# Ordering of the prefetched mixture weights in the Vector engine's set-up for the top-2 mixture phase

A Trainium2 kernel in raw Bass, reviewed for correctness before it was run.

## The reference

~~~python
import numpy as np
import jax
import jax.numpy as jnp
def _softmax(x, axis=-1):
    return jax.nn.softmax(x, axis=axis)
def _gelu(x):
    return jax.nn.gelu(x, approximate=True)
def _silu(x):
    return jax.nn.silu(x)
def _sigmoid(x):
    return jax.nn.sigmoid(x)
def _layernorm(x, axis=-1, eps=1e-05):
    m = jnp.mean(x, axis=axis, keepdims=True)
    v = jnp.var(x, axis=axis, keepdims=True)
    return (x - m) / jnp.sqrt(v + eps)
def _scatter_add(tgt, idx, src, axis=0):
    return tgt.at[idx].add(src)
def _segment_sum(src, seg, n):
    return jax.ops.segment_sum(src, seg, n)
kernel_name = 'mk_metaformer_d2_conv_nchw128_r2_36a2cf'
def setup_inputs(seed: int=0):
    np.random.seed(seed)
    _w = jnp.asarray
    def _rec_inputs():
        import jax
        import jax.numpy as jnp
        _gk = jax.random.key(seed)
        x = -0.000125 + 0.9999 * jax.random.normal(jax.random.fold_in(_gk, 1), (4, 64, 128, 128), jnp.float32)
        return x
    x = _rec_inputs()
    def _L0_conv_setup():
        import jax, jax.numpy as jnp
        import numpy as np
        C = 64
        B, H, W = (4, 128, 128)
        def haar_dwt(x):
            b_, c_, h_, w_ = x.shape
            xr = x.reshape(b_, c_, h_ // 2, 2, w_ // 2, 2)
            a = xr[:, :, :, 0, :, 0]
            b = xr[:, :, :, 0, :, 1]
            c = xr[:, :, :, 1, :, 0]
            d = xr[:, :, :, 1, :, 1]
            ll = (a + b + c + d) * 0.5
            lh = (a + b - c - d) * 0.5
            hl = (a - b + c - d) * 0.5
            hh = (a - b - c + d) * 0.5
            return (ll, lh, hl, hh)
        def haar_idwt(ll, lh, hl, hh):
            a = (ll + lh + hl + hh) * 0.5
            b = (ll + lh - hl - hh) * 0.5
            c = (ll - lh + hl - hh) * 0.5
            d = (ll - lh - hl + hh) * 0.5
            b_, c_, h2, w2 = ll.shape
            out = jnp.stack([jnp.stack([a, b], axis=-1), jnp.stack([c, d], axis=-1)], axis=-2)
            out = out.transpose(0, 1, 2, 4, 3, 5)
            return out.reshape(b_, c_, 2 * h2, 2 * w2)
        key = jax.random.key(seed)
        kx, = jax.random.split(key, 1)
        x = jax.random.normal(kx, (B, C, H, W), dtype=jnp.float32)
        s_ll = jnp.ones((C,), jnp.float32)
        s_lh = jnp.full((C,), 0.5, jnp.float32)
        s_hl = jnp.full((C,), 0.5, jnp.float32)
        s_hh = jnp.zeros((C,), jnp.float32)
        w1 = np.zeros((C, 4 * C), np.float32)
        w2 = np.zeros((4 * C, C), np.float32)
        idx = np.arange(C)
        for j in range(4):
            w1[idx, idx + j * C] = 0.5
            w2[idx + j * C, idx] = 0.5
        return {'x': x, 's_ll': s_ll, 's_lh': s_lh, 's_hl': s_hl, 's_hh': s_hh, 'w1': jnp.asarray(w1), 'b1': jnp.zeros((C,), jnp.float32), 'w2': jnp.asarray(w2), 'b2': jnp.zeros((4 * C,), jnp.float32)}
    _L0_conv_all = _L0_conv_setup()
    _L0_conv_in = {k: v for k, v in _L0_conv_all.items() if k in ('s_ll', 's_lh', 's_hl', 's_hh', 'w1', 'b1', 'w2', 'b2')}
    del _L0_conv_all
    def _L0_ffn_setup():
        import jax, jax.numpy as jnp
        import numpy as np
        B, S, D, E, H, O, K = (256, 1024, 64, 32, 256, 64, 8)
        key = jax.random.key(seed)
        k0, k1, k2, k3 = jax.random.split(key, 4)
        x = jax.random.normal(k0, (B, S, D), dtype=jnp.float32)
        gate_w = jax.random.normal(k1, (E, D), dtype=jnp.float32) * (1.0 / np.sqrt(D))
        gate_b = jnp.zeros((E,), dtype=jnp.float32)
        weight1 = jax.random.uniform(k2, (E, D + 1, H), dtype=jnp.float32, minval=-1.0, maxval=1.0) * (1.0 / np.sqrt(D + 1))
        weight2 = jax.random.uniform(k3, (E, H + 1, O), dtype=jnp.float32, minval=-1.0, maxval=1.0) * (1.0 / np.sqrt(H + 1))
        return {'x': x, 'gate_w': gate_w, 'gate_b': gate_b, 'weight1': weight1, 'weight2': weight2}
    _L0_ffn_all = _L0_ffn_setup()
    _L0_ffn_in = {k: v for k, v in _L0_ffn_all.items() if k in ('gate_w', 'gate_b', 'weight1', 'weight2')}
    del _L0_ffn_all
    def _L1_conv_setup():
        import jax, jax.numpy as jnp
        import numpy as np
        from jax import lax
        C = 64
        KS = 9
        PAD = KS // 2
        def _conv1d(r, w):
            return lax.conv_general_dilated(r, w, window_strides=(1,), padding=[(PAD, PAD)], dimension_numbers=('NCH', 'OIH', 'NCH'))
        def _pass_once(x, w, vertical, reverse):
            if not vertical:
                x = jnp.transpose(x, (0, 1, 3, 2))
            if reverse:
                x = jnp.flip(x, axis=2)
            xs = jnp.moveaxis(x, 2, 0)
            def step(carry, xi):
                y = xi + jax.nn.relu(_conv1d(carry, w))
                return (y, y)
            _, ys = lax.scan(step, xs[0], xs[1:])
            out = jnp.concatenate([xs[:1], ys], axis=0)
            out = jnp.moveaxis(out, 0, 2)
            if reverse:
                out = jnp.flip(out, axis=2)
            if not vertical:
                out = jnp.transpose(out, (0, 1, 3, 2))
            return out
        key = jax.random.key(seed)
        kx, k1, k2, k3, k4 = jax.random.split(key, 5)
        B, H, W = (8, 64, 128)
        std = (1.0 / (C * KS)) ** 0.5
        x = jax.random.normal(kx, (B, C, H, W), dtype=jnp.float32)
        w_ud = jax.random.normal(k1, (C, C, KS), dtype=jnp.float32) * std
        w_du = jax.random.normal(k2, (C, C, KS), dtype=jnp.float32) * std
        w_lr = jax.random.normal(k3, (C, C, KS), dtype=jnp.float32) * std
        w_rl = jax.random.normal(k4, (C, C, KS), dtype=jnp.float32) * std
        return {'x': x, 'w_ud': w_ud, 'w_du': w_du, 'w_lr': w_lr, 'w_rl': w_rl}
    _L1_conv_all = _L1_conv_setup()
    _L1_conv_in = {k: v for k, v in _L1_conv_all.items() if k in ('w_ud', 'w_du', 'w_lr', 'w_rl')}
    del _L1_conv_all
    def _L1_ffn_setup():
        import jax, jax.numpy as jnp
        import numpy as np
        B, N, D, C, E, K = (8, 4096, 64, 64, 8, 2)
        key = jax.random.key(seed)
        k0, k1, k2 = jax.random.split(key, 3)
        x = jax.random.normal(k0, (B, N, D), dtype=jnp.float32)
        router_w = jax.random.normal(k1, (D, E), dtype=jnp.float32) * 0.05
        router_b = jnp.zeros((E,), dtype=jnp.float32)
        expert_w = jax.random.normal(k2, (E, D, C), dtype=jnp.float32) * (1.0 / np.sqrt(D))
        expert_b = jnp.zeros((E, C), dtype=jnp.float32)
        return {'x': x, 'router_w': router_w, 'router_b': router_b, 'expert_w': expert_w, 'expert_b': expert_b}
    _L1_ffn_all = _L1_ffn_setup()
    _L1_ffn_in = {k: v for k, v in _L1_ffn_all.items() if k in ('router_w', 'router_b', 'expert_w', 'expert_b')}
    del _L1_ffn_all
    return {'x': x, 'L0_conv_s_ll': _L0_conv_in['s_ll'], 'L0_conv_s_lh': _L0_conv_in['s_lh'], 'L0_conv_s_hl': _L0_conv_in['s_hl'], 'L0_conv_s_hh': _L0_conv_in['s_hh'], 'L0_conv_w1': _L0_conv_in['w1'], 'L0_conv_b1': _L0_conv_in['b1'], 'L0_conv_w2': _L0_conv_in['w2'], 'L0_conv_b2': _L0_conv_in['b2'], 'L0_ffn_gate_w': _L0_ffn_in['gate_w'], 'L0_ffn_gate_b': _L0_ffn_in['gate_b'], 'L0_ffn_weight1': _L0_ffn_in['weight1'], 'L0_ffn_weight2': _L0_ffn_in['weight2'], 'L1_conv_w_ud': _L1_conv_in['w_ud'], 'L1_conv_w_du': _L1_conv_in['w_du'], 'L1_conv_w_lr': _L1_conv_in['w_lr'], 'L1_conv_w_rl': _L1_conv_in['w_rl'], 'L1_ffn_router_w': _L1_ffn_in['router_w'], 'L1_ffn_router_b': _L1_ffn_in['router_b'], 'L1_ffn_expert_w': _L1_ffn_in['expert_w'], 'L1_ffn_expert_b': _L1_ffn_in['expert_b']}
def reference(x, L0_conv_s_ll, L0_conv_s_lh, L0_conv_s_hl, L0_conv_s_hh, L0_conv_w1, L0_conv_b1, L0_conv_w2, L0_conv_b2, L0_ffn_gate_w, L0_ffn_gate_b, L0_ffn_weight1, L0_ffn_weight2, L1_conv_w_ud, L1_conv_w_du, L1_conv_w_lr, L1_conv_w_rl, L1_ffn_router_w, L1_ffn_router_b, L1_ffn_expert_w, L1_ffn_expert_b):
    import jax
    import jax.numpy as jnp
    def _L0_conv_ref(x, s_ll, s_lh, s_hl, s_hh, w1, b1, w2, b2):
        import jax, jax.numpy as jnp
        import numpy as np
        C = 64
        B, H, W = (4, 128, 128)
        def haar_dwt(x):
            b_, c_, h_, w_ = x.shape
            xr = x.reshape(b_, c_, h_ // 2, 2, w_ // 2, 2)
            a = xr[:, :, :, 0, :, 0]
            b = xr[:, :, :, 0, :, 1]
            c = xr[:, :, :, 1, :, 0]
            d = xr[:, :, :, 1, :, 1]
            ll = (a + b + c + d) * 0.5
            lh = (a + b - c - d) * 0.5
            hl = (a - b + c - d) * 0.5
            hh = (a - b - c + d) * 0.5
            return (ll, lh, hl, hh)
        def haar_idwt(ll, lh, hl, hh):
            a = (ll + lh + hl + hh) * 0.5
            b = (ll + lh - hl - hh) * 0.5
            c = (ll - lh + hl - hh) * 0.5
            d = (ll - lh - hl + hh) * 0.5
            b_, c_, h2, w2 = ll.shape
            out = jnp.stack([jnp.stack([a, b], axis=-1), jnp.stack([c, d], axis=-1)], axis=-2)
            out = out.transpose(0, 1, 2, 4, 3, 5)
            return out.reshape(b_, c_, 2 * h2, 2 * w2)
        orig_dtype = x.dtype
        xf = x.astype(jnp.float32)
        ll, lh, hl, hh = haar_dwt(xf)
        ll = ll * jnp.exp(s_ll)[None, :, None, None]
        lh = lh * jnp.exp(s_lh)[None, :, None, None]
        hl = hl * jnp.exp(s_hl)[None, :, None, None]
        hh = hh * jnp.exp(s_hh)[None, :, None, None]
        subbands = jnp.concatenate([ll, lh, hl, hh], axis=1)
        low_proj = jnp.einsum('bchw,oc->bohw', subbands, w1) + b1[None, :, None, None]
        restored = jnp.einsum('bchw,oc->bohw', low_proj, w2) + b2[None, :, None, None]
        ll_r, lh_r, hl_r, hh_r = jnp.split(restored, 4, axis=1)
        rec = haar_idwt(ll_r, lh_r, hl_r, hh_r)
        return rec.astype(orig_dtype)
    def _L0_ffn_ref(x, gate_w, gate_b, weight1, weight2):
        import jax, jax.numpy as jnp
        import numpy as np
        B, S, D, E, H, O, K = (256, 1024, 64, 32, 256, 64, 8)
        Bn, Sn, Dn = x.shape
        logits = jnp.einsum('bsd,ed->bse', x, gate_w) + gate_b
        probs = jax.nn.softmax(logits, axis=1)
        vals, idx = jax.lax.top_k(probs.transpose(0, 2, 1), K)
        topv = vals.transpose(0, 2, 1)
        topi = idx.transpose(0, 2, 1)
        flat_idx = topi.reshape(Bn, K * E)
        gathered = jnp.take_along_axis(x, flat_idx[:, :, None], axis=1)
        gathered = gathered.reshape(Bn, K, E, Dn)
        pooled = jnp.einsum('bked,bke->bed', gathered, topv)
        ones = jnp.ones((E, Bn, 1), dtype=x.dtype)
        h = jnp.concatenate([pooled.transpose(1, 0, 2), ones], axis=-1)
        h = jax.nn.gelu(jnp.einsum('ebd,edh->ebh', h, weight1), approximate=False)
        h = jnp.concatenate([h, ones], axis=-1)
        out = jnp.einsum('ebh,eho->ebo', h, weight2)
        out = out.transpose(1, 0, 2)
        weighted = jnp.einsum('beo,bke->bkeo', out, topv).reshape(Bn, K * E, O)
        outputs = jnp.zeros((Bn, Sn, O), dtype=x.dtype)
        outputs = outputs.at[jnp.arange(Bn)[:, None], flat_idx].add(weighted)
        return outputs
    def _L1_conv_ref(x, w_ud, w_du, w_lr, w_rl):
        import jax, jax.numpy as jnp
        import numpy as np
        from jax import lax
        C = 64
        KS = 9
        PAD = KS // 2
        def _conv1d(r, w):
            return lax.conv_general_dilated(r, w, window_strides=(1,), padding=[(PAD, PAD)], dimension_numbers=('NCH', 'OIH', 'NCH'))
        def _pass_once(x, w, vertical, reverse):
            if not vertical:
                x = jnp.transpose(x, (0, 1, 3, 2))
            if reverse:
                x = jnp.flip(x, axis=2)
            xs = jnp.moveaxis(x, 2, 0)
            def step(carry, xi):
                y = xi + jax.nn.relu(_conv1d(carry, w))
                return (y, y)
            _, ys = lax.scan(step, xs[0], xs[1:])
            out = jnp.concatenate([xs[:1], ys], axis=0)
            out = jnp.moveaxis(out, 0, 2)
            if reverse:
                out = jnp.flip(out, axis=2)
            if not vertical:
                out = jnp.transpose(out, (0, 1, 3, 2))
            return out
        x = _pass_once(x, w_ud, vertical=True, reverse=False)
        x = _pass_once(x, w_du, vertical=True, reverse=True)
        x = _pass_once(x, w_lr, vertical=False, reverse=False)
        x = _pass_once(x, w_rl, vertical=False, reverse=True)
        return x
    def _L1_ffn_ref(x, router_w, router_b, expert_w, expert_b):
        import jax, jax.numpy as jnp
        import numpy as np
        B, N, D, C, E, K = (8, 4096, 64, 64, 8, 2)
        router_probs = jax.nn.softmax(x @ router_w + router_b, axis=-1)
        top_p, top_i = jax.lax.top_k(router_probs, K)
        top_p = top_p / jnp.sum(top_p, axis=-1, keepdims=True)
        expert_out = jnp.einsum('bnd,edc->bnec', x, expert_w) + expert_b
        gathered = jnp.take_along_axis(expert_out, top_i[..., None], axis=2)
        return jnp.einsum('bnk,bnkc->bnc', top_p, gathered)
    def _gn(v, G=32, eps=1e-05):
        B_, C_, H_, W_ = v.shape
        g = v.reshape(B_, G, C_ // G, H_, W_)
        m = jnp.mean(g, axis=(2, 3, 4), keepdims=True)
        s = jnp.var(g, axis=(2, 3, 4), keepdims=True)
        return ((g - m) / jnp.sqrt(s + eps)).reshape(v.shape)
    def _ln_c(v, eps=1e-06):
        m = jnp.mean(v, axis=1, keepdims=True)
        s = jnp.var(v, axis=1, keepdims=True)
        return (v - m) / jnp.sqrt(s + eps)
    def _ln_t(v, eps=1e-05):
        m = jnp.mean(v, axis=-1, keepdims=True)
        s = jnp.var(v, axis=-1, keepdims=True)
        return (v - m) / jnp.sqrt(s + eps)
    def _to_tokens(v):
        B_, C_, H_, W_ = v.shape
        return v.reshape(B_, C_, H_ * W_).transpose(0, 2, 1)
    def _from_tokens(t, like):
        B_, C_, H_, W_ = like.shape
        return t.transpose(0, 2, 1).reshape(B_, C_, H_, W_)
    x = x + _L0_conv_ref(_ln_c(x), L0_conv_s_ll, L0_conv_s_lh, L0_conv_s_hl, L0_conv_s_hh, L0_conv_w1, L0_conv_b1, L0_conv_w2, L0_conv_b2)
    t = _to_tokens(x)
    t = t + _L0_ffn_ref(_ln_t(t), L0_ffn_gate_w, L0_ffn_gate_b, L0_ffn_weight1, L0_ffn_weight2)
    x = _from_tokens(t, x)
    x = x + _L1_conv_ref(_ln_c(x), L1_conv_w_ud, L1_conv_w_du, L1_conv_w_lr, L1_conv_w_rl)
    t = _to_tokens(x)
    t = t + _L1_ffn_ref(_ln_t(t), L1_ffn_router_w, L1_ffn_router_b, L1_ffn_expert_w, L1_ffn_expert_b)
    x = _from_tokens(t, x)
    return x
_drawn_inputs = setup_inputs
def setup_inputs(seed=0):
    import zlib
    import numpy as np
    out = dict(_drawn_inputs(seed))
    spreads = {'L0_conv_s_ll': (1.0, 0.2),
     'L0_conv_s_lh': (0.5, 0.6),
     'L0_conv_s_hl': (0.5, 0.6),
     'L0_conv_s_hh': (0.0, 0.8),
     'L0_conv_b1': (0.0, 0.467),
     'L0_conv_b2': (0.0, 0.1),
     'L0_ffn_gate_b': (0.0, 0.8),
     'L1_ffn_router_b': (0.0, 0.1),
     'L1_ffn_expert_b': (0.0, 0.8)}
    factors = {'L0_ffn_gate_w': 8.0, 'L0_ffn_weight1': 8.0, 'L0_ffn_weight2': 8.0}
    for name, (base, spread) in spreads.items():
        noise = np.random.default_rng([zlib.crc32(name.encode()), seed]).standard_normal(out[name].shape)
        drawn = base * np.exp(spread * noise) if base else spread * noise
        out[name] = jnp.asarray(drawn.astype(out[name].dtype))
    for name, factor in factors.items():
        out[name] = (out[name] * factor).astype(out[name].dtype)
    return out
~~~

## The kernel before

This version failed with a data race:

~~~text
RaceCondition: Single-core race (core 0)
READ(g_rt) without proper synchronization with prior op WRITE(g_rt) that updates g_mix_loaded to 32, but this READ only waited on g_mix_loaded >= 0. The prior op is SDMA packets on HWDGE queue of SP (qSPDynamicHW) engines 0,1,2,3,4,5,6,7,8,9,10,11,12,13,14,15 (#416 on engine 0).
Prior Instruction I-5253 :  SP DMACopy out=[dt.float32@g_rt_set:[[16, 64], [1, 8]]] in=[dt.float32@in_L1_ffn_router_w_set:[[8, 64], [1, 8]]] queue=qSPDynamicHW mode=Copy oob_is_err=True cce_op=AluOpType.bypass single_packet=False ant_dge_precooked=False  update:S[g_mix_loaded]+=16
Current Instruction I-7681 : DVE TensorCopy out=[dt.float32@tm_rx_set+128:[[144, 128], [1, 16]]] in=[dt.float32@g_rt_set:[[16, 128], [1, 16]]] 
~~~

Parts that the change does not touch are left out, as marked.

~~~python
import numpy as np
import concourse.bass as bass
from concourse import mybir
from contextlib import ExitStack
F32 = mybir.dt.float32
F32R = mybir.dt.float32r
BF16 = mybir.dt.bfloat16
U32 = mybir.dt.uint32
ACT = mybir.ActivationFunctionType
ALU = mybir.AluOpType
AXX = mybir.AxisListType.X
P = 128
B, C, H, W = 4, 64, 128, 128
HP, WP = H // 2, W // 2
JR = 4
N = JR * W
NG = HP // JR
CHUNKS = NG * B
SLOT = B * HP * WP
TOK = HP * W
E0, HID, K0 = 32, 256, 8
E1 = 8
TAPS = 9
ND = 5
PAD = 8
SENTINEL = 2.0
EPS_C, EPS_T = 1e-6, 1e-5
# ... lines 28 to 44 left out
LN_EXP_SET = 6
# ... lines 46 to 60 left out
class Mem:
    def __init__(self, nc, ctx, phase):
        self.nc, self.ctx, self.phase = nc, ctx, phase
    def sb(self, name, shape, dt=F32):
        return self.ctx.enter_context(self.nc.sbuf_tensor(f"{self.phase}_{name}", shape, dt))
    def ps(self, name, shape=(P, 512), dt=F32):
        return self.ctx.enter_context(self.nc.psum_tensor(f"{self.phase}_{name}", list(shape), dt))
    def sem(self, name):
        return self.ctx.enter_context(self.nc.semaphore(f"{self.phase}_{name}"))
    def sems(self, name, n):
        return [self.sem(f"{name}{i}") for i in range(n)]
MIX_LOADS = 2 + 12 + 1 + 2
def load_mixture(sp, g, a):
    def load(dst, src):
        sp.dma_start(dst, src, allow_slow_non_contiguous=True).then_inc(g.mix_loaded, 16)
    for h in range(2):
        load(g.wexp[h * C:h * C + C], a["expert_w"][h:E1:2].rearrange("p d c -> d p c"))
# ... lines 78 to 94 left out
def setup_block0(nc, g, a):
    with ExitStack() as ctx:
# ... lines 97 to 113 left out
        NL = 2 * 8 + 1 + 4 + 1
        with nc.Block() as block:
# ... lines 116 to 139 left out
            def _(dve):
# ... lines 141 to 169 left out
                T = psT[:, 0:4 * C].rearrange("p (j o) -> p j o", j=4)
# ... lines 171 to 201 left out
def wavelet_mixer(nc, g, a):
    U = 8
    S_VAR, S_LOW, S_REC, S_TOK, S_TVAR = 1, 2, 3, 4, 5
    AHEAD = 2
    LAG = S_TVAR + 1
# ... lines 207 to 615 left out
def apply_and_first_scan(nc, g, a):
    LINES = 2 * JR
    BEHIND = LINES + 2
    SWITCH = NG // 2
# ... lines 620 to 938 left out
def top2_mixture(nc, g, a, y_out):
    G2 = 2 * E1
    BLOCKS = 6
    ROWS = BLOCKS * G2
    TILES = N // P
    TW = P + G2
    GR = 2 * TILES * 2
    EP = E1 // 2
    UNITS = 2 * EP
    PAIRS = CHUNKS // 2
    NEVER = -1.0e30
    LINKS, POOL_LINKS = 10, 5
    ND_SEM = 4 * 16
    with ExitStack() as ctx:
# ... lines 953 to 964 left out
        Z = [[m.sb(f"Z{i}{h}", [P, N]) for h in range(2)] for i in range(2)]
        xh, xl, Cmr = m.sb("xh", [P, N], F32R), m.sb("xl", [P, N], F32R), m.sb("Cmr", [P, P], F32R)
        sqt = m.sb("sqt", [P, 4, C])
        V, LV = (m.sb(n, [P, GR]) for n in ("V", "LV"))
        R = [m.sb(f"R{u}", [P, GR]) for u in range(2)]
        L0, L, EX, A_, F1, F2 = (m.sb(n, [P, GR, E1]) for n in ("L0", "L", "EX", "A", "F1", "F2"))
        m1, total = m.sb("m1", [P, GR]), m.sb("total", [P, GR])
        GG = m.sb("GG", [P, 2, 2 * TILES, G2])
# ... lines 973 to 998 left out
        with nc.Block() as block:
# ... lines 1000 to 1037 left out
                    for i in range(2):
                        load_x2(0, u, i)
                steps(sp, step, tail=1)
                for i in range(2):
                    sp.wait_ge(y_st[i], 16 * 2 * PAIRS)
            @block.tensor
            def _(pe):
                pe.wait_ge(prep_done, 1)
                def centre(k, u, i):
                    n = (2 * k + u) * 2 + i
                    wait(pe, s["xparts"], n + 1)
                    wait(pe, s["readA"], n)
                    pe.matmul(bankA[:], Cmr[:], xh[:], start=True, stop=False)
                    pe.matmul(bankA[:], Cmr[:], xl[:], start=False, stop=True).then_inc(s["centred"], 1)
                def tiles(k, u, i):
                    n = (2 * k + u) * 2 + i
                    wait(pe, s["xcs"], n + 1)
                    wait(pe, s["readB"], n)
                    wait(pe, s["gcopied"], n - 5)
                    for bank, t0, done in ((bankB, 2, "tiledB"), (bankA, 0, "tiledA")):
                        for t in range(2):
                            at = (t0 + t) * P
                            last = pe.matmul(bank[:, t * TW:t * TW + TW], nS[u][i][:, at:at + P], rx[:],
                                             start=True, stop=True)
                        last.then_inc(s[done], 1)
                def turn_gates(k, u, i, read):
                    wait(pe, s["gates"], 2 * k + u + 1)
                    wait(pe, s["gcopied"], (2 * k + u) * 2 + i)
                    wait(pe, s["readB"], read)
                    for t in range(TILES):
                        last = pe.transpose(bankB[0:ROWS, t * P:t * P + P],
                                            gp[u][:, i * TILES + t].rearrange("p a l e -> p (a l e)").bitcast(F32),
                                            rx[:, 0:P])
                    last.then_inc(s["turned"], 1)
                def broadcast(k, u, q):
                    i, ep = divmod(q, EP)
                    t = 2 * k + u
                    if ep == 0:
                        wait(pe, s["gcopied"], 2 * t + i + 1)
                    for h in range(2):
                        wait(pe, s["z"], (t * UNITS + q - 2) * 2 + h + 1)
                        at = h * E1 + 2 * ep
                        pe.matmul(pg[q % 2][h][:], sel[:, at:at + 2].rearrange("p e c -> p (e c)"), gT[i][:],
                                  start=True, stop=True).then_inc(s["bcast"], 1)
                def biases(k, u, i):
                    wait(pe, s["y"], (2 * k + u) * 2 + i - 1)
                    pe.matmul(po[i][:], bias[:], gT[i][:], start=True, stop=False, skip_group_check=True)
                def experts(k, u, q):
                    i, ep = divmod(q, EP)
                    wait(pe, s["z"], ((2 * k + u) * UNITS + q) * 2 + 2)
                    for h in range(2):
                        last = pe.matmul(po[i][h * C:h * C + C, :], wexp[:, ep], Z[q % 2][h][:],
                                         start=False, stop=(ep == EP - 1), skip_group_check=True)
                    last.then_inc(s["zmm"], 1)
                def step(k, u):
                    n = (2 * k + u) * 2
                    near, ex = back(k, u, 2, 2), back(k, u, 3, 2)
                    read = [min(n + c, CHUNKS) if isinstance(k, int) else n + c for c in (1, 2)]
                    for q in range(UNITS):
                        if now(k, u) and q in (0, 3):
                            centre(k, u, q // 3)
                        if now(k, u) and q in (1, 5):
                            tiles(k, u, q // 4)
                        if now(*ex) and q == 2:
                            turn_gates(*ex, 1, read[0])
                        if now(*near) and q == 6:
                            turn_gates(*near, 0, read[1])
                        if now(*ex) and q % EP == 0:
                            biases(*ex, q // EP)
                        if q + 1 < UNITS and now(*ex):
                            broadcast(*ex, q + 1)
                        if q + 1 == UNITS and now(*near):
                            broadcast(*near, 0)
                        if now(*ex):
                            experts(*ex, q)
                steps(pe, step)
            @block.scalar
            def _(act):
                load_ln_exp(nc, act)
                def high_part(k, u, i):
                    n = (2 * k + u) * 2 + i
                    wait(act, s["x3"], n + 1)
                    wait(act, s["centred"], n)
                    settle(act, g.settled)
                    act.activation(xh[:].rearrange("p (v n) -> p v n", v=2), xview(k, u, i), ACT.Copy
                                   ).then_inc(s["xhigh"], 1)
                def copy_centred(k, u, i):
                    n = (2 * k + u) * 2 + i
                    wait(act, s["centred"], n + 1)
                    wait(act, s["tiledA"], n - 3)
                    wait(act, nd_in[u][i], k * ND_SEM)
                    act.activation(nS[u][i][:], bankA[:], ACT.Copy).then_inc(s["xcs"], 1)
                def read_tiles(k, u, i):
                    n = (2 * k + u) * 2 + i
                    if i == 0:
                        wait(act, s["lnv"], 2 * k + u)
                        wait(act, s["logits_used"], 2 * k + u)
                    for bank, t0, done, free in ((bankB, 2, "tiledB", "readB"), (bankA, 0, "tiledA", "readA")):
                        wait(act, s[done], n + 1)
                        rows = (i * TILES + t0) * 2
                        tv = bank[:, 0:2 * TW].rearrange("p (t x) -> p t x", t=2)
                        for t in range(2):
                            for h in range(2):
                                r = rows + 2 * t + h
                                act.activation(sqt[:, 2 * t + h], tv[:, t, h * C:h * C + C], ACT.Square,
                                               accum_out=V[:, r:r + 1]).then_inc(act_chain, 1)
                        act.activation(L0[:, rows:rows + 4, :].rearrange("p (t h) e -> p t (h e)", h=2),
                                       tv[:, :, P:TW], ACT.Copy).then_inc(s["logits"], 1)
                        act.wait_ge(act_chain, (n + 1) * 8 - (4 if t0 else 0))
                        act.wait_ge(s["logits"], 2 * n + (1 if t0 else 2))
                        settle(act, s[free])
                def rstd(k, u):
                    t = 2 * k + u
                    act.activation(LV[:], V[:], ACT.Ln, bias=g.eps[:, 1:2], scale=1.0 / C).then_inc(s["lnv"], 1)
                    wait(act, s["gates"], t - 1)
                    act.wait_ge(s["lnv"], t + 1)
                    act.activation(R[u][:], LV[:], ACT.Exp, scale=-0.5).then_inc(s["rstd"], 1)
                def copy_gates(k, u, i):
                    n = (2 * k + u) * 2 + i
                    wait(act, s["turned"], n + 1)
                    wait(act, s["zmm"], (n - 1) * EP)
                    act.activation(gT[i][:], bankB[0:ROWS, :], ACT.Copy).then_inc(s["gcopied"], 1)
                def step(k, u):
                    after, before, near, ex = (back(k, u, d, 2) for d in (-1, 1, 2, 3))
                    if now(k, u):
                        copy_centred(k, u, 0)
                        high_part(k, u, 1)
                        read_tiles(k, u, 0)
                    if now(*before):
                        wait(act, s["shifted"], 2 * before[0] + before[1] + 1)
                        act.activation(EX[:], L[:], ACT.Exp).then_inc(s["exp"], 1)
                    if now(*ex):
                        copy_gates(*ex, 1)
                    if now(k, u):
                        copy_centred(k, u, 1)
                        read_tiles(k, u, 1)
                    if now(k, u):
                        rstd(k, u)
                    if now(*near):
                        copy_gates(*near, 0)
                    if now(*after):
                        high_part(*after, 0)
                high_part(0, 0, 0)
                steps(act, step, tail=1)
            @block.gpsimd
            def _(pool):
                def low_part(k, u, i):
                    wait(pool, s["xhigh"], (2 * k + u) * 2 + i + 1)
                    settle(pool, g.settled)
                    pool.tensor_tensor(xl[:].rearrange("p (v n) -> p v n", v=2), xview(k, u, i),
                                       xh[:].rearrange("p (v n) -> p v n", v=2).bitcast(F32), ALU.subtract
                                       ).then_inc(s["xparts"], 1)
                def scale(k, u):
                    t = 2 * k + u
                    wait(pool, s["rstd"], t + 1)
                    wait(pool, s["logits"], 4 * t + 4)
                    pool.tensor_tensor(L[:], L0[:], over(R[u][:]), ALU.mult).then_inc(s["logits_used"], 1)
                    pool.wait_ge(s["logits_used"], t + 1)
                    pool.tensor_tensor(L[:], L[:], rbias[:].unsqueeze(1).to_broadcast(wide), ALU.add
                                       ).then_inc(s["scaled"], 1)
                def weigh(k, u):
                    t = 2 * k + u
                    link = Chain(pool, pool_chain, base=t * POOL_LINKS)
                    wait(pool, s["chosen"], t + 1)
                    link(pool.tensor_tensor(F1[:], F1[:], F2[:], ALU.add))
                    wait(pool, s["exp"], t + 1)
                    pool.tensor_tensor(F1[:], F1[:], EX[:], ALU.mult).then_inc(s["weighed"], 1)
                def split(k, u):
                    t = 2 * k + u
                    link = Chain(pool, pool_chain, base=t * POOL_LINKS, count=1)
                    wait(pool, s["inverse"], t + 1)
                    wait(pool, s["turned"], 2 * t - 2)
                    plain = GG[:, 1].rearrange("p t (h e) -> p (t h) e", h=2)
                    scaled = GG[:, 0].rearrange("p t (h e) -> p (t h) e", h=2)
                    both = GG[:].rearrange("p k t e -> p t k e")
                    none = zero[:].unsqueeze(2).unsqueeze(3).to_broadcast(list(both.shape))
                    link(pool.tensor_tensor(plain, F1[:], over(total[:]), ALU.mult))
                    link(pool.tensor_tensor(scaled, plain, over(R[u][:]), ALU.mult))
                    link(pool.tensor_tensor(gp[u][:, :, 0:2, 0], both, none, ALU.add))
                    link(pool.tensor_tensor(gp[u][:, :, 0:2, 1], both, gp[u][:, :, 0:2, 0].bitcast(F32), ALU.subtract))
                    pool.tensor_tensor(gp[u][:, :, 2], gp[u][:, :, 1].bitcast(F32), none, ALU.add).then_inc(s["gates"], 1)
                def step(k, u):
                    after, before = back(k, u, -1, 2), back(k, u, 1, 2)
                    if now(k, u):
                        low_part(k, u, 1)
                    if now(*before):
                        weigh(*before)
                    if now(*after):
                        low_part(*after, 0)
                    if now(k, u):
                        scale(k, u)
                    if now(*before):
                        split(*before)
                pool.wait_ge(prep_done, 1)
                low_part(0, 0, 0)
                steps(pool, step, tail=1)
            @block.vector
            def _(dve):
                link = Chain(dve, chain0)
                dve.memset(zero[:], 0.0)
                dve.tensor_copy(rx[:, P:TW], g.rt[:])
                link(dve.tensor_tensor(rx[:, 0:P], g.Cm[:], g.J[:], ALU.add))
                dve.tensor_copy(Cmr[:], g.Cm[:])
                for e in range(E1):
                    dve.memset(rev[:, e:e + 1], float(E1 - e))
                link(dve.memset(sel[:].bitcast(F32), 0.0))
                link(dve.memset(bias[:].bitcast(F32), 0.0))
                link(dve.tensor_tensor(r16[:], rx[0:ROWS, 0:G2], rx[0:ROWS, G2:2 * G2], ALU.add))
                for q in range(2, BLOCKS):
                    link(dve.tensor_tensor(r16[:], r16[:], rx[0:ROWS, q * G2:(q + 1) * G2], ALU.add))
                dve.tensor_copy(sel[0:2 * G2], bcast(r16[0:2 * G2], 2, C))
                link(dve.tensor_reduce(hmask[:], r16[:].rearrange("p (h e) -> p h e", h=2), AXX, ALU.add))
                dve.wait_ge(g.mix_loaded, 16 * MIX_LOADS)
                link(dve.tensor_tensor(bb[:], bcast(bn[:], 1, 2), bcast(hmask[:], 2, C), ALU.mult))
                flat = bb[:].rearrange("p h c -> p (h c)")
                link(dve.tensor_copy(bhi[:], flat))
                dve.tensor_copy(bias[2 * G2:4 * G2], bhi[2 * G2:4 * G2].bitcast(F32))
                link(dve.tensor_tensor(bias[4 * G2:ROWS], flat[4 * G2:ROWS], bhi[4 * G2:ROWS].bitcast(F32),
                                       ALU.subtract))
                dve.memset(m1[:], 0.0).then_inc(prep_done, 1)
                dve.wait_ge(prep_done, 1)
                def x3(k, u, i):
                    wait(dve, x2_in[u][i], k * 16 + 16)
                    xv = xview(k, u, i).rearrange("p v (j w) -> p v j w", j=JR)
                    dve.tensor_tensor(xv, natural(x2[u][i][:]), xv, ALU.add).then_inc(s["x3"], 1)
                def z_of(k, u, q, h):
                    i, ep = divmod(q, EP)
                    t = 2 * k + u
                    wait(dve, s["bcast"], (t * UNITS + q) * 2 + h + 1)
                    wait(dve, s["zmm"], t * UNITS + q - 1)
                    if ep == 0 and h == 0:
                        wait(dve, nd_in[u][i], (k + 1) * ND_SEM)
                    dve.tensor_tensor(Z[q % 2][h][:], pg[q % 2][h][:], nd[u][i][:, h, :], ALU.mult
                                      ).then_inc(s["z"], 1)
                def y_of(k, u, i):
                    n = (2 * k + u) * 2 + i
                    wait(dve, s["zmm"], (n + 1) * EP)
                    wait(dve, y_st[i], (2 * k + u) * 32)
                    dve.tensor_tensor(natural(yo[i][:]), po[i][:].rearrange("p (v j w) -> p v j w", v=2, j=JR),
                                      xview(k, u, i).rearrange("p v (j w) -> p v j w", j=JR), ALU.add
                                      ).then_inc(s["y"], 1)
                def choose(k, u, n):
                    t = 2 * k + u
                    revb = rev[:].unsqueeze(1).to_broadcast(wide)
                    def linked(instruction, count):
                        instruction.then_inc(chain, 1)
                    def before(count):
                        dve.wait_ge(chain, t * LINKS + count)
                    if n == 0:
                        wait(dve, s["scaled"], t + 1)
                        linked(dve.tensor_reduce(m1[:], L[:], AXX, ALU.max), 1)
                    elif n == 1:
                        before(1)
                        dve.tensor_tensor(L[:], L[:], over(m1[:]), ALU.subtract).then_inc(s["shifted"], 1)
                    elif n == 2:
                        dve.wait_ge(s["shifted"], t + 1)
                        linked(dve.scalar_tensor_tensor(A_[:], L[:], 0.0, revb, ALU.is_equal, ALU.mult), 2)
                    elif n == 3:
                        before(2)
                        linked(dve.tensor_reduce(m1[:], A_[:], AXX, ALU.max), 3)
                    elif n == 4:
                        wait(dve, s["gates"], t)
                        before(3)
                        linked(dve.tensor_tensor(F1[:], A_[:], over(m1[:]), ALU.is_equal), 4)
                    elif n == 5:
                        wait(dve, s["exp"], t + 1)
                        before(4)
                        linked(dve.scalar_tensor_tensor(L[:], F1[:], NEVER, L[:], ALU.mult, ALU.add), 5)
                    elif n == 6:
                        before(5)
                        linked(dve.tensor_reduce(m1[:], L[:], AXX, ALU.max), 6)
                    elif n == 7:
                        before(6)
                        linked(dve.tensor_tensor(A_[:], L[:], over(m1[:]), ALU.is_equal), 7)
                    elif n == 8:
                        before(7)
                        linked(dve.tensor_tensor(A_[:], A_[:], revb, ALU.mult), 8)
                    elif n == 9:
                        before(8)
                        linked(dve.tensor_reduce(m1[:], A_[:], AXX, ALU.max), 9)
                    elif n == 10:
                        before(9)
                        dve.tensor_tensor(F2[:], A_[:], over(m1[:]), ALU.is_equal).then_inc(s["chosen"], 1)
                    elif n == 11:
                        wait(dve, s["weighed"], t + 1)
                        linked(dve.tensor_reduce(total[:], F1[:], AXX, ALU.add), 10)
                    elif n == 12:
                        before(10)
                        dve.reciprocal(total[:], total[:]).then_inc(s["inverse"], 1)
                slots = [((0,), (1,)), ((2,), ()), ((3,), (4,)), ((5,), (6,)), ((7,), (8,)), ((9,), (10,)), ((), (11,)), ((), (12,))]
                def step(k, u):
                    after, before, ex, last = (back(k, u, d, 2) for d in (-1, 1, 3, 4))
                    for q in range(UNITS):
                        if now(*after) and q == 6:
                            x3(*after, 0)
                        if now(k, u) and q == 1:
                            x3(k, u, 1)
                        if now(*last) and q == 0:
                            y_of(*last, 1)
                        if now(*ex) and q == 5:
                            y_of(*ex, 0)
                        for h in range(2):
                            if now(*ex):
                                z_of(*ex, q, h)
                            if now(*before):
                                for n in slots[q][h]:
                                    choose(*before, n)
                x3(0, 0, 0)
                steps(dve, step, tail=1)
class Shared:
    pass
def metaformer_kernel(nc, a, out):
    g = Shared()
    with ExitStack() as ctx:
        m = Mem(nc, ctx, "g")
        g.x1s = nc.dram_tensor("x1s", [CHUNKS, P, N], F32).ap()
        g.x1tok = nc.dram_tensor("x1tok", [B, HP, W, P], F32).ap()
        g.x2s = nc.dram_tensor("x2s", [CHUNKS, P, N], F32).ap()
        g.Cm, g.J = m.sb("Cm", [P, P]), m.sb("J", [P, P])
        g.eps = m.sb("eps", [P, 2])
        g.b1, g.gate_b = m.sb("b1", [C, 1]), m.sb("gate_b", [P, 1])
        g.experts_loaded, g.settled = m.sem("experts_loaded"), m.sem("settled")
        g.wexp, g.bn = m.sb("wexp", [P, E1 // 2, C]), m.sb("bn", [12 * E1, C])
        g.rbias, g.rt, g.mix_loaded = m.sb("rbias", [P, E1]), m.sb("rt", [P, 2 * E1]), m.sem("mix_loaded")
        g.weight_sems = [m.sem(f"w_{n}") for n in ("ld", "id", "tn", "cp", "ch", "dn", "pads")]
        g.scan_sems = [[m.sem(f"{n}{r}") for n in ("hi", "full", "lo", "conv", "turned")] for r in range(2)]
        g.X = m.sb("X", [P, 2 * SLOT])
        v = Views(g.X, 0)
        g.xr = [v.take(N) for _ in range(8)]
        g.sq, g.rr, g.nn, g.tsq = ([v.take(N) for _ in range(2)] for _ in range(4))
        g.lowS = [v.take(N // 2, parts=C + 1) for _ in range(2)]
        g.ts = [v.take(N) for _ in range(4)]
        g.trs = v.take(N)
        v = Views(g.X, 2 * (TOK + PAD))
        g.W1, g.W2 = v.take(E0, HID), v.take(E0, 2, C)
        g.ident, g.Alow, g.Brec, g.Gc = v.take(P), v.take(2, C), v.take(2, P), v.take(2 * E0)
        g.w2bias = v.take(C, parts=E0)
        g.small_at = v.at
        with ExitStack() as early:
            me = Mem(nc, early, "g")
            g.E = me.sb("E", [P, 2 * TOK + PAD])
            setup_block0(nc, g, a)
            wavelet_mixer(nc, g, a)
            g.D = me.sb("D", [P, B, P])
            expert_choice(nc, g, a)
            g.Thi, g.Tlo = ({0: me.sb(n, [P, ND * P], F32R)} for n in ("Th", "Tl"))
            g.yh, g.yl = me.sb("yh0", [P, B, 68], F32R), me.sb("yl0", [P, B, 68], F32R)
            scan_weights(nc, g, a, (0,), True)
            apply_and_first_scan(nc, g, a)
        with ExitStack() as mid:
            mm = Mem(nc, mid, "g")
            g.Thi, g.Tlo = ({i: mm.sb(f"{n}{i}", [P, ND * P], F32R) for i in (1, 2, 3)} for n in ("Thi", "Tlo"))
            g.yh, g.yl = mm.sb("yh", [P, B, 68], F32R), mm.sb("yl", [P, B, 68], F32R)
            g.ybuf = [mm.sb(f"yb{r}", [P, B, 64]) for r in range(2)]
            scan_weights(nc, g, a, (1, 2, 3), False)
            for i in (1, 2, 3):
                scan_pass(nc, g, a, i)
        top2_mixture(nc, g, a, out)
_INPUTS = {"x": "x", "s_ll": "L0_conv_s_ll", "s_lh": "L0_conv_s_lh", "s_hl": "L0_conv_s_hl",
           "s_hh": "L0_conv_s_hh", "w1": "L0_conv_w1", "b1": "L0_conv_b1", "w2": "L0_conv_w2",
           "b2": "L0_conv_b2", "gate_w": "L0_ffn_gate_w", "gate_b": "L0_ffn_gate_b",
           "weight1": "L0_ffn_weight1", "weight2": "L0_ffn_weight2", "w_ud": "L1_conv_w_ud",
           "w_du": "L1_conv_w_du", "w_lr": "L1_conv_w_lr", "w_rl": "L1_conv_w_rl",
           "router_w": "L1_ffn_router_w", "router_b": "L1_ffn_router_b",
           "expert_w": "L1_ffn_expert_w", "expert_b": "L1_ffn_expert_b"}
def kernel(**inputs):
    import concourse.bacc as bacc
    from concourse.bass_utils import run_bass_kernel_spmd
    nc = bacc.Bacc("TRN2", target_bir_lowering=False, num_devices=1)
    arrays, args = {}, {}
    for short, name in _INPUTS.items():
        arr = np.ascontiguousarray(inputs[name])
        arrays[f"in_{name}"] = arr
        args[short] = nc.dram_tensor(f"in_{name}", arr.shape, mybir.dt.from_np(arr.dtype),
                                     kind="ExternalInput").ap()
    y = nc.dram_tensor("y", (B, C, H, W), F32, kind="ExternalOutput").ap()
    metaformer_kernel(nc, args, y)
    return run_bass_kernel_spmd(nc, [arrays], core_ids=[0]).results[0]["y"]
~~~

## The change

The mixture's expert weights, biases and router matrix are prefetched by `load_mixture` into shared SBUF tensors, and every load increments `g.mix_loaded`. The Vector engine then builds the phase's constants: the joined identity-and-router operand `rx`, the gate selector `sel` and the split bias matrix `bias`. The change has the Vector engine wait for all the mixture loads before its first use of them, the copy of `g.rt` into `rx`. The single wait then covers `g.rt`, `g.bn` and, through `prep_done`, the other engines' use of `g.wexp` and `g.rbias`.

~~~diff
--- before.py
+++ after.py
@@ -1234,8 +1234,9 @@
             @block.vector
             def _(dve):
                 link = Chain(dve, chain0)
                 dve.memset(zero[:], 0.0)
+                dve.wait_ge(g.mix_loaded, 16 * MIX_LOADS)
                 dve.tensor_copy(rx[:, P:TW], g.rt[:])
                 link(dve.tensor_tensor(rx[:, 0:P], g.Cm[:], g.J[:], ALU.add))
                 dve.tensor_copy(Cmr[:], g.Cm[:])
                 for e in range(E1):
@@ -1246,9 +1247,8 @@
                 for q in range(2, BLOCKS):
                     link(dve.tensor_tensor(r16[:], r16[:], rx[0:ROWS, q * G2:(q + 1) * G2], ALU.add))
                 dve.tensor_copy(sel[0:2 * G2], bcast(r16[0:2 * G2], 2, C))
                 link(dve.tensor_reduce(hmask[:], r16[:].rearrange("p (h e) -> p h e", h=2), AXX, ALU.add))
-                dve.wait_ge(g.mix_loaded, 16 * MIX_LOADS)
                 link(dve.tensor_tensor(bb[:], bcast(bn[:], 1, 2), bcast(hmask[:], 2, C), ALU.mult))
                 flat = bb[:].rearrange("p h c -> p (h c)")
                 link(dve.tensor_copy(bhi[:], flat))
                 dve.tensor_copy(bias[2 * G2:4 * G2], bhi[2 * G2:4 * G2].bitcast(F32))
~~~

## The check

The check is the build for the chip, then a run in the instruction-level simulator with its race detector on. The run must end, and the outputs must be finite and agree with the reference within bounds. The ways it can end:

A. it passes
B. a data race: two accesses to the same memory (SBUF, PSUM or DRAM) that nothing orders, a PSUM bank conflict among them
C. a semaphore race: a wait that different increments can meet, or an increment or clear that is not ordered with a wait and can change what the wait sees
D. deadlock or hang: instructions wait on each other for ever, whether the build finds the cycle, the simulator stops, or the run times out
E. NaN or inf turns up in an output or on the way
F. wrong values: finite, but they differ from the reference by more than the check allows
G. a read of memory that was never written or still holds another tile's data, or an access out of bounds
H. the build refuses the kernel: no space, an operand or instruction that the hardware rules do not allow, or a check of the builder such as low-precision accumulation
I. the chip stops the program with an error

## The review, before the run

**The reported race.** `dve.tensor_copy(rx[:, P:TW], g.rt[:])` read `g.rt` with no wait on its DMAs. `dve.wait_ge(g.mix_loaded, 16 * MIX_LOADS)` now stands directly before it. Only `memset(zero)` is earlier, and it touches no loaded data.

**Count.** `MIX_LOADS` is 2 + 12 + 1 + 2 = 17, so the wait is for 272. `g.rt` is reported at value 32, which fits one wexp and one rt load per half. Twelve bias loads fill `bn` (12 x 8 = 96 rows) and one fills `rbias`, giving 17. A full-total wait cannot be met by a partial mix of completions. The loads were issued well before this phase (I-5253 against I-7681), so the earlier wait closes no cycle.

**Other readers.** `bn` is read later on the same engine. PE reads the expert weights and Pool the router bias after `wait_ge(prep_done, 1)`. That increment follows the DVE wait. ACT starts behind `x3`, which DVE issues after its own wait on `prep_done`.

**Set-up chain.** `rx` is complete before `r16` reads it, because linked operations lie between. The memsets of `sel` and `bias` are linked before their partial overwrites. `Cm + J` appears meant to be the identity, so `r16` marks p % 16. Bias rows 32:64 hold the high part and 64:96 the low part, matching the gate blocks from `split`.

**PSUM banks A and B.** `centre` n waits for `readA` n, and `tiles` n for `xcs` n+1 and `readB` n. With t = 2k+u, `tiles` 2t+1 waits for `gcopied` 2t-4, which covers gate chunk 2t-5 turned at q = 2. `tiles` 2t+2 waits for 2t-3, covering chunk 2t-4 turned at q = 6. `turn_gates` waits for the chunk's bankB read, clamped in the tail.

**Expert banks.** `broadcast` q waits for the `z` of q-2. `z_of` waits for `zmm` 8t+q-1, so `Z[q % 2]` is free. `biases` waits for the previous `y` on the same `po[i]`. `copy_gates` n waits for `(n - 1) * EP`, the end of chunk n-2.

**Routing buffers.** DVE has ten links per step, equal to `LINKS`. Pool has one plus four, equal to `POOL_LINKS`. `F1`, `F2` and `total` are protected by `gates`, `EX` through `weighed`, `R[u]` by `gates` t-1, and `gp[u]` by `turned` 2t-2.

**Order across engines.** In step t, DVE needs `scaled` from Pool's previous step, ACT's exp needs DVE's q = 0 result, and Pool's `weigh` needs both. PE's q = 2 turn needs the ACT read of tile 0, which waits only on earlier work. No cycle was found. ACT waits follow `act_chain` at 8 per chunk. `y_st` ends at 1024, two stores for each of 32 steps.

**Numerics.** Centring and gates use high and low float32r parts, and the expert products are fp32. Ties go to the lower index through `rev`. The variance scale is 1/C with the token epsilon.

**Least trust.** The shown rt load writes one 64 x 8 block of a [128, 16] tensor. If the other half fills the diagonal block, the off-diagonal blocks need a memset that lies outside the visible lines. Without it the copy would read memory that was never written. The SP block that fills `nd` and reloads `x2` is also hidden. The earlier run stopped at the start of this phase, so that run says nothing about its body. The visible waits close every hazard found, but these hidden parts keep the remaining doubt.

Chances: A 0.66, B 0.11, C 0.02, D 0.05, E 0.03, F 0.07, G 0.04, H 0.01, I 0.01.

Forecast: A

## The result

The version passed the check.

## Why

**The copy of the router matrix.** The earlier run decides this place. Its report has the Vector engine read `g_rt` after having "only waited on g_mix_loaded >= 0", with nothing ordering that read after a load that writes it. `dve.wait_ge(g.mix_loaded, 16 * MIX_LOADS)` now stands directly before `dve.tensor_copy(rx[:, P:TW], g.rt[:])`, and the same check ends in a pass.

**The value waited for.** `MIX_LOADS` is 2 + 12 + 1 + 2 = 17, so the wait is for 272. All loads share one semaphore, and only the full total is safe. The reported write brings it to 32 and covers 64 partitions by 8 columns, while the copy reads 128 by 16. A wait for 32 would therefore have left other loads open. The Trainium skill ("DMA: Bandwidth & Descriptors") adds that the engines of several transfers in flight fill a shared count in any mixture, so a partial value does not name a transfer.

**The readers further on.** The old position already covered `bn`. The new one is earlier on the same queue, so it still does. PE and Pool wait for `prep_done`, which the Vector engine raises after the wait, so their operands are ordered too. Deleting the old wait without placing the new one would have exposed `bn`.

**No new deadlock.** Between the new and old positions the Vector engine only does set-up, with no increment in those lines that another engine's visible wait names. Waiting earlier holds nobody who must act first.

**bankB.** Tile matmuls and gate transposes share it. In `tiles`, `wait(pe, s["gcopied"], n - 5)` makes chunk 2t+1 wait for 2t-4 copies, which include chunk 2t-5, turned at q = 2. Chunk 2t+2 waits for 2t-3, which includes chunk 2t-4, turned at q = 6. With `n - 6`, this wait would no longer cover the latest gate copy, and the order would rest on other waits, such as those for `gcopied` in `broadcast` and the one for `xcs`, whose ScalarE copy is issued after that `copy_gates`. That variant was not run.

**L.** Pool's `scale` rewrites it for the next step. In Pool's `step`, `weigh(*before)` comes first and waits for `chosen` and `exp`, so the Vector engine and ScalarE have finished with the old values. With those two calls swapped, Pool could overwrite L during the selection. That was not run either.

**Bias and gates.** `split` produces six blocks of 16 rows: scaled high and low, plain high and low, then plain high and low again. `sel` uses rows 0:32, the high bias part rows 32:64 and the low part rows 64:96, so each gate block meets its operand.

**What stays open.** The lines that fill `nd`, reload `x2` and prepare the off-diagonal blocks of `g.rt` are left out. The simulator fills unwritten memory with NaN, and the outputs were finite and agreed with the reference. This indicates that those blocks hold suitable values, but not by which line. The margin of the agreement is not shown.

## On a chip

A chip run was not shown. ScalarE evaluates `Ln` and `Exp` from piecewise cubics with a measurable error, as the Trainium skill ("ScalarE: Activation LUTs") states, and the code feeds them into the normalisation and the gates. Whether such an error could change a close top-2 choice after the router bias is added, and whether the simulator reproduces it, is not settled by anything shown.

## The review in hindsight

The review forecast A, which was right. The deciding step was to join the reported access to the new line and then count: 17 loads, 272, and "A full-total wait cannot be met by a partial mix of completions." It also followed the moved wait to its other dependants through `prep_done`, which is a place where moving a wait can do harm.

Its doubt about the off-diagonal blocks of `g.rt` was fair, since the lines that would settle it are left out, and it gave that doubt only a small chance.

There is a real gap. The paragraph on routing buffers lists `F1`, `F2`, `total`, `EX`, `R[u]` and `gp[u]`, but never closes the reuse of `L`, which Pool writes, the Vector engine changes in place and ScalarE reads. The guard is visible: `weigh(*before)` precedes `scale(k, u)` in Pool's step and waits for both `chosen` and `exp`. The verdict did not suffer, but the list was shorter than the set of shared buffers.

## What to carry to other kernels

When a wait is moved, list every read behind the old place and every semaphore through which other engines inherited it, and check that the new place still comes before all of them. When several loads in flight together share one semaphore, wait for the total of all of them, because a partial count does not say which load has landed. A race report such as this one names one pair, so the rest of the phase still has to be traced.
